# Third exponent buffer for the edge ELU pass, and the count inversion spread over all six pair slots of a turn

A Trainium2 kernel in raw Bass, reviewed for correctness before it was run.

## The reference

~~~python
import numpy as np
import jax
import jax.numpy as jnp
def _softmax(x, axis=-1):
    return jax.nn.softmax(x, axis=axis)
def _gelu(x):
    return jax.nn.gelu(x, approximate=True)
def _silu(x):
    return jax.nn.silu(x)
def _sigmoid(x):
    return jax.nn.sigmoid(x)
def _layernorm(x, axis=-1, eps=1e-05):
    m = jnp.mean(x, axis=axis, keepdims=True)
    v = jnp.var(x, axis=axis, keepdims=True)
    return (x - m) / jnp.sqrt(v + eps)
def _scatter_add(tgt, idx, src, axis=0):
    return tgt.at[idx].add(src)
def _segment_sum(src, seg, n):
    return jax.ops.segment_sum(src, seg, n)
kernel_name = 'mk_gnn_preln_d1_gnn_r8_573406'
def setup_inputs(seed: int=0):
    np.random.seed(seed)
    _w = jnp.asarray
    def _rec_inputs():
        import jax
        import jax.numpy as jnp
        _gk = jax.random.key(seed)
        x = -0.000202 + 1 * jax.random.normal(jax.random.fold_in(_gk, 1), (6250, 128), jnp.float32)
        src = jax.random.randint(jax.random.fold_in(_gk, 2), (200000,), 0, 6250, jnp.int32)
        dst = jnp.minimum((6250 * jax.random.uniform(jax.random.fold_in(_gk, 3), (200000,)) ** 2.0).astype(jnp.int32), 49999)
        _o = jnp.argsort(dst, stable=True)
        src = src[_o]
        dst = dst[_o]
        edge_attr_128 = -5.16925e-05 + 1.00005 * jax.random.normal(jax.random.fold_in(_gk, 12), (200000, 128), jnp.float32)
        return (x, src, dst, edge_attr_128)
    x, src, dst, edge_attr_128 = _rec_inputs()
    def _L0_gnn_setup():
        import jax, jax.numpy as jnp
        import numpy as np
        C = 128
        N_NODES = 6250
        N_EDGES = 100000
        BN_EPS = 1e-05
        def batchnorm(h, w, b):
            mu = jnp.mean(h, axis=0)
            var = jnp.mean((h - mu) ** 2, axis=0)
            return (h - mu) * jax.lax.rsqrt(var + BN_EPS) * w + b
        key = jax.random.key(seed)
        ks = jax.random.split(key, 10)
        lim1 = 1.0 / np.sqrt(2 * C)
        lim2 = 1.0 / np.sqrt(2 * C)
        return {'x': jax.random.normal(ks[0], (N_NODES, C), dtype=jnp.float32), 'edge_index': jax.random.randint(ks[1], (2, N_EDGES), 0, N_NODES), 'edge_attr': jax.random.normal(ks[2], (N_EDGES, C), dtype=jnp.float32), 'u': jax.random.normal(ks[3], (256, C), dtype=jnp.float32), 'batch': jax.random.randint(ks[4], (N_NODES,), 0, 256), 'w1': jax.random.uniform(ks[5], (C, 2 * C), jnp.float32, -lim1, lim1), 'b1': jax.random.uniform(ks[6], (C,), jnp.float32, -lim1, lim1), 'bn1_w': jnp.ones((C,), jnp.float32), 'bn1_b': jnp.zeros((C,), jnp.float32), 'w2': jax.random.uniform(ks[7], (C, 2 * C), jnp.float32, -lim2, lim2), 'b2': jax.random.uniform(ks[8], (C,), jnp.float32, -lim2, lim2), 'bn2_w': jnp.ones((C,), jnp.float32), 'bn2_b': jnp.zeros((C,), jnp.float32)}
    _L0_gnn_all = _L0_gnn_setup()
    _L0_gnn_in = {k: v for k, v in _L0_gnn_all.items() if k in ('u', 'w1', 'b1', 'bn1_w', 'bn1_b', 'w2', 'b2', 'bn2_w', 'bn2_b')}
    del _L0_gnn_all
    return {'x': x, 'src': src, 'dst': dst, 'edge_attr_128': edge_attr_128, 'L0_gnn_u': _L0_gnn_in['u'], 'L0_gnn_w1': _L0_gnn_in['w1'], 'L0_gnn_b1': _L0_gnn_in['b1'], 'L0_gnn_bn1_w': _L0_gnn_in['bn1_w'], 'L0_gnn_bn1_b': _L0_gnn_in['bn1_b'], 'L0_gnn_w2': _L0_gnn_in['w2'], 'L0_gnn_b2': _L0_gnn_in['b2'], 'L0_gnn_bn2_w': _L0_gnn_in['bn2_w'], 'L0_gnn_bn2_b': _L0_gnn_in['bn2_b']}
def reference(x, src, dst, edge_attr_128, L0_gnn_u, L0_gnn_w1, L0_gnn_b1, L0_gnn_bn1_w, L0_gnn_bn1_b, L0_gnn_w2, L0_gnn_b2, L0_gnn_bn2_w, L0_gnn_bn2_b):
    import jax
    import jax.numpy as jnp
    def _L0_gnn_ref(x, edge_index, edge_attr, u, batch, w1, b1, bn1_w, bn1_b, w2, b2, bn2_w, bn2_b):
        import jax, jax.numpy as jnp
        import numpy as np
        C = 128
        N_NODES = 6250
        N_EDGES = 100000
        BN_EPS = 1e-05
        def batchnorm(h, w, b):
            mu = jnp.mean(h, axis=0)
            var = jnp.mean((h - mu) ** 2, axis=0)
            return (h - mu) * jax.lax.rsqrt(var + BN_EPS) * w + b
        row, col = (edge_index[0], edge_index[1])
        n = x.shape[0]
        h = jnp.concatenate([x[row], edge_attr], axis=1)
        h = h @ w1.T + b1
        h = jax.nn.elu(batchnorm(h, bn1_w, bn1_b))
        s = jax.ops.segment_sum(h, col, num_segments=n)
        cnt = jax.ops.segment_sum(jnp.ones((h.shape[0],), h.dtype), col, num_segments=n)
        agg = s / jnp.maximum(cnt, 1.0)[:, None]
        out = jnp.concatenate([x, agg], axis=1) @ w2.T + b2
        return jax.nn.elu(batchnorm(out, bn2_w, bn2_b))
    edge_index = jnp.stack([src, dst])
    batch0 = jnp.zeros((6250,), jnp.int32)
    h = jnp.maximum(_layernorm(x, axis=-1), 0.0)
    x = x + _L0_gnn_ref(h, edge_index, edge_attr_128, L0_gnn_u, batch0, L0_gnn_w1, L0_gnn_b1, L0_gnn_bn1_w, L0_gnn_bn1_b, L0_gnn_w2, L0_gnn_b2, L0_gnn_bn2_w, L0_gnn_bn2_b)
    return x
_drawn_inputs = setup_inputs
def setup_inputs(seed=0):
    import zlib
    import numpy as np
    out = dict(_drawn_inputs(seed))
    spreads = {'L0_gnn_bn1_w': (1.0, 0.586),
     'L0_gnn_bn1_b': (0.0, 0.8),
     'L0_gnn_bn2_w': (1.0, 0.2),
     'L0_gnn_bn2_b': (0.0, 0.1)}
    factors = {'L0_gnn_b1': 8.0, 'L0_gnn_b2': 8.0}
    for name, (base, spread) in spreads.items():
        noise = np.random.default_rng([zlib.crc32(name.encode()), seed]).standard_normal(out[name].shape)
        drawn = base * np.exp(spread * noise) if base else spread * noise
        out[name] = jnp.asarray(drawn.astype(out[name].dtype))
    for name, factor in factors.items():
        out[name] = (out[name] * factor).astype(out[name].dtype)
    return out
~~~

## The kernel before

This version passed the check below.

Parts that the change does not touch are left out, as marked.

~~~python
from contextlib import ExitStack
import concourse.bass as bass
from concourse import mybir
F32 = mybir.dt.float32
BF16 = mybir.dt.bfloat16
I32 = mybir.dt.int32
U32 = mybir.dt.uint32
ALU = mybir.AluOpType
ACT = mybir.ActivationFunctionType
AX_X = mybir.AxisListType.X
ds = bass.ds
P = 128
K = 4
GE = P * K
U = 12
H = 3
CU = U // H
EB = 6
NPS = 3
PU = U // 2
WIN = 48
WARM = 96
BANK = 512
LN_EPS = 1e-5
BN_EPS = 1e-5
LT = 7
def wait(eng, sem, value):
    if isinstance(value, int) and value <= 0:
        return
    eng.wait_ge(sem, value)
def norm(it, s, unroll):
    return it + s // unroll, s % unroll
def exists(it):
    return not (isinstance(it, int) and it < 0)
def gnn_kernel(nc, x, src, dst, edge_attr, w1, b1, bn1_w, bn1_b, w2, b2, bn2_w, bn2_b, out):
    N, C = x.shape
    E = edge_attr.shape[0]
    assert C == P
    NT = -(-N // P)
    NP = NT * P
    N_LAST = N - (NT - 1) * P
    LTURNS = NT // LT
    assert LTURNS * LT == NT
    FULL = E // GE
    TURNS = FULL // U
    SHORT = FULL - TURNS * U
    assert TURNS >= 3 and SHORT == EB and FULL % H == 0
    TAIL_ROWS = (E - FULL * GE) // K
    assert 0 < TAIL_ROWS < P and FULL * GE + TAIL_ROWS * K == E
    GROUPS = FULL + 1
    BLK = -(-GROUPS // P)
    B_ROWS = FULL - (BLK - 1) * P
    TAIL_E = TAIL_ROWS * K
    TAIL = (TURNS, SHORT)
    CHUNKS = FULL // H
    SWIN = BANK
    NWIN = -(-N // SWIN)
    TABLE = max(NWIN * SWIN, N + WIN)
    COLS = -(-N // (TURNS - 1))
    assert COLS * (TURNS - 1) <= TABLE and COLS <= GROUPS * K
    CH = BANK
    CHF = N // CH
    U3 = 2
    TURNS3 = CHF // U3
    assert TURNS3 * U3 == CHF and TURNS3 >= 3
    CH_TAIL = N - CHF * CH
    assert CH_TAIL <= P
    p_dram = nc.dram_tensor("p_table", [NP, C], F32, kind="Internal").ap()
    z_dram = nc.dram_tensor("z_edges", [CHUNKS + 1, P, H * GE], F32, kind="Internal").ap()
    base_dram = nc.dram_tensor("base_row_dram", [BLK * P], I32, kind="Internal").ap()
    with ExitStack() as ctx:
        def sb(name, shape, dt=F32):
            return ctx.enter_context(nc.sbuf_tensor(name, shape, dt))
        def sem(name):
            return ctx.enter_context(nc.semaphore(name))
        ps = ctx.enter_context(nc.psum_tensor("ps", [P, 8, BANK], F32))
        ident = sb("ident", [P, P])
        ones_bf = sb("ones_bf", [P, P], BF16)
        minus_half = sb("minus_half", [P, LT])
        minus_one = sb("minus_one", [P, LT])
        ln_eps = sb("ln_eps", [P, LT])
# ... lines 82 to 88 left out
        hT = sb("hT", [P, NP])
        agg = sb("agg", [P, 2, TABLE])
        agg_flat = agg[:, :, :].rearrange("p a n -> p (a n)")
        src_idx = sb("src_idx", [P, GROUPS, K], I32)
        rel_dst = sb("rel_dst", [P, GROUPS, K])
        abs_dst = sb("abs_dst", [P, GROUPS, K])
        base_row = sb("base_row", [1, BLK * P], I32)
        flag = sb("flag", [1, 1], I32)
        IB = BLK * GE
        assert 5 * IB <= 2 * TABLE
        raw = [agg_flat[:, i * IB:(i + 1) * IB] for i in range(5)]
        src_raw = raw[0].bitcast(I32).rearrange("p (j e) -> p j e", j=BLK)
        dst_raw = raw[1].bitcast(I32).rearrange("p (j e) -> p j e", j=BLK)
        src_f, dst_f, rel_f = [r.rearrange("p (j e) -> p j e", j=BLK) for r in raw[2:5]]
        dmin = sb("dmin", [P, BLK])
        dmax = sb("dmax", [P, BLK])
        dspan = sb("dspan", [P, BLK])
        dspan1 = sb("dspan1", [P, 1])
        span_all = sb("span_all", [1, 1])
        base_i = sb("base_i", [P, BLK], I32)
        edge_buf = sb("edge_buf", [P, 2 * EB + U + 4, GE])
        e_buf = edge_buf[:, 0:EB, :]
        z_buf = edge_buf[:, EB:2 * EB, :]
        g_buf = edge_buf[:, 2 * EB:2 * EB + U, :]
        t_buf = edge_buf[:, 2 * EB + U:, :]
        zi_buf = edge_buf[:, 0:U, :]
        f_buf = g_buf[:, 0:6, :]
        m_buf = g_buf[:, 6:12, :]
        x_buf = t_buf
        idx_now = sb("idx_now", [P, U, K], I32)
        hot_bf = sb("hot_bf", [P, NPS, K, WIN], BF16)
        one_hot = sb("one_hot", [P, NPS, 2, K, WARM])
        win_sum = sb("win_sum", [P, 2, 2, WIN])
        stats = sb("stats", [P, GROUPS, 6])
        inverse = src_idx[:, :, :].rearrange("p g k -> p (g k)").bitcast(F32)[:, 0:COLS]
        bn_mv = sb("bn_mv", [P, 2])
        bn_k = sb("bn_k", [P, 5])
        stats2 = sb("stats2", [P, CHF + 1, 6])
        bn2_mv = sb("bn2_mv", [P, 2])
        bn2_k = sb("bn2_k", [P, 5])
        h_st = e_buf[:, 0:2, :].rearrange("p a b -> p (a b)")[:, 0:LT * P]
        hT_st = e_buf[:, 2:4, :].rearrange("p a b -> p (a b)")[:, 0:LT * P]
        p_st = e_buf[:, 4:6, :].rearrange("p a b -> p (a b)")[:, 0:LT * P]
        ln_st = g_buf[:, 0, 0:NT * 6].rearrange("p (t f) -> p t f", f=6)
        ln_mv = g_buf[:, 1, 0:NT * 2].rearrange("p (t f) -> p t f", f=2)
        rstd, ln_bias = [g_buf[:, 2, i * NT:(i + 1) * NT] for i in range(2)]
        x_cleared = sem("x_cleared")
        x_first = sem("x_first")
        x_second = sem("x_second")
        x_in = sem("x_in")
        w_in = sem("w_in")
        vec_in = sem("vec_in")
        idx_cleared = sem("idx_cleared")
        src_in = sem("src_in")
        dst_in = sem("dst_in")
        ident_zero = sem("ident_zero")
# ... lines 145 to 186 left out
        lin_ready = sem("lin_ready")
        elu_ready = sem("elu_ready")
        elu_turned = sem("elu_turned")
        elu_edges = sem("elu_edges")
# ... lines 191 to 204 left out
        slow_added = sem("slow_added")
        cnt_step = sem("cnt_step")
        ratio_ready = sem("ratio_ready")
        mean_ready = sem("mean_ready")
# ... lines 209 to 217 left out
        res_out = [sem(f"res_out{s}") for s in range(U3)]
        e_full = edge_attr[0:FULL * GE, :].rearrange("(g p k) c -> p g (k c)", p=P, k=K)
        e_tail = edge_attr[FULL * GE:E, :].rearrange("(p k) c -> p (k c)", k=K)
        out_full = out[0:CHF * CH, :].rearrange("(n t p) c -> p n t c", p=P, t=CH // P)
        def count(it, s):
            return it * U + s
        edge_bank = [ps[:, b, :] for b in range(NPS)]
        z_bank = [ps[:, NPS + b, :] for b in range(NPS)]
        win_bank = [ps[:, 6 + b, :] for b in range(2)]
        def uses(it, s, depth):
# ... lines 228 to 237 left out
        def load_indices(eng, raw_idx, ids, landed):
            b0 = (BLK - 1) * P * GE
            eng.dma_start(raw_idx[:, 0:BLK - 1, :], ids[0:b0].rearrange("(j g e) -> g j e", g=P, e=GE)).then_inc(landed, 16)
            eng.dma_start(raw_idx[0:B_ROWS, BLK - 1, :], ids[b0:FULL * GE].rearrange("(g e) -> g e", e=GE)).then_inc(landed, 16)
            eng.dma_start(raw_idx[B_ROWS:B_ROWS + 1, BLK - 1, 0:TAIL_E],
                          ids[FULL * GE:E].rearrange("(g e) -> g e", g=1)).then_inc(landed, 16)
            eng.dma_start(raw_idx[B_ROWS:B_ROWS + 1, BLK - 1, TAIL_E:GE],
                          ids[FULL * GE:FULL * GE + GE - TAIL_E].rearrange("(g e) -> g e", g=1)).then_inc(landed, 16)
        def node_chunks(eng, step):
            for s in range(U3):
                step(0, s, CH)
# ... lines 249 to 254 left out
        def _(sp):
# ... lines 256 to 277 left out
            def load_edges(it, c):
                n = count(it, c * H)
                half = c % 2
                wait(sp, e_turned, n - EB + H)
                sp.dma_start(e_buf[:, half * H:(half + 1) * H, :], e_full[:, ds(n, H), :]).then_inc(e_in[half], 16)
            def store_z(it, c):
                half = c % 2
                wait(sp, z_saved, count(it, c * H + H))
                sp.dma_start(z_dram[ds(it * CU + c, 1), :, :].rearrange("n p f -> (n p) f"),
                             z_buf[:, half * H:(half + 1) * H, :].rearrange("p a b -> p (a b)")).then_inc(z_out[half], 16)
            def turn_b(it, groups, base_step=False):
                for c in range(groups // H):
# ... lines 290 to 305 left out
            for c in range(n_tail - 2, n_tail):
                store_z(TURNS, c)
            sp.wait_ge(z_saved, GROUPS)
            sp.dma_start(z_dram[CHUNKS, :, 0:TAIL_E], z_buf[:, 0, 0:TAIL_E]).then_inc(z_out[0], 16)
            sp.wait_ge(e_turned, GROUPS)
            sp.wait_ge(z_out[0], 16 * (CHUNKS // 2 + 1))
            sp.wait_ge(z_out[1], 16 * (CHUNKS // 2))
            def load_z(it, c):
                if isinstance(it, int) and it == 0 and c == 2:
                    sp.wait_ge(z_counted, GROUPS)
                wait(sp, elu_ready, (it - 1) * PU + -(-(c * H + H) // 2))
                sp.dma_start(zi_buf[:, c * H:(c + 1) * H, :].rearrange("p a b -> p (a b)"),
                             z_dram[ds(it * CU + c, 1), :, :].rearrange("n p f -> (n p) f")).then_inc(z_in[c], 16)
# ... lines 319 to 323 left out
            with sp.If(wide < WIN):
                edge_turns(sp, turn_c)
                sp.wait_ge(elu_ready, (TURNS - 1) * PU + -(-(SHORT + 1) // 2))
                sp.dma_start(zi_buf[:, SHORT, 0:TAIL_E], z_dram[CHUNKS, :, 0:TAIL_E]).then_inc(z_in[SHORT // H], 16)
            with sp.Else():
                sp.wait_ge(z_counted, GROUPS)
                with sp.Fori(0, CHUNKS) as n:
                    for s in range(H):
                        sp.wait_ge(slow_elu, n * H + s + 1)
                        sp.dma_start(e_buf[:, 0, :], z_dram[ds(n, 1), :, s * GE:(s + 1) * GE].rearrange("n p f -> (n p) f")).then_inc(slow_in, 16)
                sp.wait_ge(slow_elu, FULL + 1)
                sp.dma_start(e_buf[:, 0, 0:TAIL_E], z_dram[CHUNKS, :, 0:TAIL_E]).then_inc(slow_in, 16)
# ... lines 336 to 347 left out
        def _(pool):
# ... lines 349 to 371 left out
            def take_indices(it, c, n):
                for s in range(c * H, c * H + H):
                    wait(pool, g_in[s], 16 * K * it)
                pool.tensor_copy(idx_now[:, c * H:c * H + n, :], src_idx[:, ds(count(it, c * H), n), :]).then_inc(idx_copied, 1)
            def gather(s, rows):
                for k in range(K):
# ... lines 378 to 382 left out
            def turn_b(it, groups):
                for c in range(groups // H):
                    pool.wait_ge(idx_copied, it * CU + c + 1)
                    wait(pool, z_ready, count(it - 1, c * H + H))
                    if isinstance(it, int) and it == TURNS and c == groups // H - 1:
                        take_indices(TURNS, c + 1, 1)
                    else:
                        take_indices(*norm(it, c + 1, CU), H)
                    for s in range(c * H, c * H + H):
# ... lines 392 to 402 left out
            pool.tensor_tensor(bn_k[:, 0:1], bn_k[:, 0:1], minus_half[:, 0:1], ALU.pow).then_inc(bn_root, 1)
            def line(it, q, groups, cols):
                m = it * PU + q
                for c in sorted({2 * q // H, (2 * q + groups - 1) // H}):
                    pool.wait_ge(z_in[c], 16 * (it + 1))
                wait(pool, elu_turned, m - NPS + 1)
            def line_now(it, q, groups, cols):
                f = q % NPS * 2
                pool.tensor_scalar(f_buf[:, f:f + 2, :].rearrange("p a b -> p (a b)")[:, 0:cols],
                                   zi_buf[:, 2 * q:2 * q + 2, :].rearrange("p a b -> p (a b)")[:, 0:cols],
                                   bn_k[:, 1:2], bn_k[:, 4:5], ALU.mult, ALU.add).then_inc(lin_ready, 1)
            def add_window(it, s):
                n = count(it, s)
                base = pool.value_load(base_row[0:1, ds(n, 1)], min_val=0, max_val=N - 1)
                wait(pool, win_copied, it * PU + s // 2 + 1)
                wait(pool, win_added, n)
                table = agg[:, 0, ds(base, WIN)]
                pool.tensor_tensor(table, table, win_sum[:, s // 2 % 2, s % 2, :], ALU.add).then_inc(win_added, 1)
            def turn_c(it, groups):
                for q in range(groups // 2):
                    after, slot = norm(it, q + 2, PU)
                    following = (after, slot, 2, 2 * GE)
                    if isinstance(it, int) and it == TURNS and slot == SHORT // 2:
                        following = (TURNS, slot, 1, TAIL_E)
                    ends = isinstance(it, int) and it == TURNS and slot > SHORT // 2
                    if not ends:
                        line(*following)
                    for s in range(2 * q - 4, 2 * q - 2):
                        before, slot = norm(it, s, U)
                        if exists(before):
                            add_window(before, slot)
                    if not ends:
                        line_now(*following)
            pool.wait_ge(flag_ready, 1)
            pool.wait_ge(base_in, 16)
            pool.wait_ge(bn1_ready, 1)
            wide = pool.value_load(flag[0:1, 0:1], min_val=0, max_val=N)
            with pool.If(wide < WIN):
                pool.wait_ge(z_ready, GROUPS)
                for q in range(2):
                    line(0, q, 2, 2 * GE)
                    line_now(0, q, 2, 2 * GE)
                edge_turns(pool, turn_c)
                for s in range(SHORT - 4, SHORT + 1):
                    add_window(*norm(TURNS, s, U))
                pool.wait_ge(win_added, GROUPS)
            with pool.Else():
                pool.wait_ge(slow_added, GROUPS * NWIN + 1)
            pool.wait_ge(cnt_step, 4 * (TURNS - 1))
            def ratio(it, s, cols):
                n = it * U3 + s
                cs = ds(n * CH, cols)
                wait(pool, mean_ready, n - 1)
                pool.tensor_tensor(z_buf[:, 4 + s, 0:cols], agg[:, 0, cs], agg[:, 1, cs], ALU.mult).then_inc(ratio_ready, 1)
            node_chunks(pool, ratio)
            pool.wait_ge(bn_step, 6)
            pool.tensor_scalar(bn2_k[:, 0:1], bn2_mv[:, 1:2], BN_EPS, None, ALU.add).then_inc(bn_root, 1)
            pool.wait_ge(bn_root, 3)
            pool.tensor_tensor(bn2_k[:, 0:1], bn2_k[:, 0:1], minus_half[:, 0:1], ALU.pow).then_inc(bn_root, 1)
        @block.tensor
        def _(pe):
            pe.wait_ge(consts_ready, 6)
            pe.wait_ge(w_in, 32)
            for i, w in enumerate((w1_sb, w2_sb)):
                for j in range(2):
                    last = pe.transpose(ps[:, 6, (2 * i + j) * C:(2 * i + j + 1) * C], w[:, j * C:(j + 1) * C], ident[:, :])
            last.then_inc(w_turned, 1)
            def turn_indices(what, ready, value, first):
                pe.wait_ge(ready, value)
                for n in range(first, first + BLK):
# ... lines 473 to 476 left out
                    for k in range(K):
                        last = pe.transpose(ps[:, 7 - n % 2, k * P:(k + 1) * P], what[:, n - first, k:GE:K], ident[:, :])
                    last.then_inc(idx_turned, 1)
            turn_indices(src_f, idx_float, 1, 0)
# ... lines 481 to 502 left out
            def turn_edges(it, s, rows):
                n = count(it, s)
                if s % H == 0:
                    pe.wait_ge(e_in[s // H % 2], 16 * (uses(it, s, EB) + 1))
                wait(pe, eT_ready, n - NPS + 1)
                for k in range(K):
                    last = pe.transpose(edge_bank[s % NPS][:, k * rows:(k + 1) * rows],
                                        e_buf[0:rows, s % EB, k * C:(k + 1) * C], ident[0:rows, 0:rows])
                last.then_inc(e_turned, 1)
            def product(it, s, rows):
                n = count(it, s)
                bank = z_bank[s % NPS]
                pe.wait_ge(eT_ready, n + 1)
                wait(pe, z_saved, n - NPS + 1)
                pe.matmul(bank[:, 0:K * rows], wT[:, 1, :], t_buf[:, s % NPS, 0:K * rows], start=True, stop=False)
                pe.wait_ge(g_in[s], 16 * K * (it + 1))
                for k in range(K):
# ... lines 520 to 522 left out
            def window_counts(it, s, rows):
# ... lines 524 to 526 left out
                for k in range(K):
                    last = pe.matmul(win_bank[s % 2][:, 0:WIN], ones_bf[0:rows, :], hot_bf[0:rows, s % NPS, k, :],
                                     start=(k == 0), stop=(k == K - 1))
                last.then_inc(cnt_ready, 1)
            def turn_b(it, groups):
                for s in range(groups):
                    if isinstance(it, int) and it == TURNS and s == groups - 1:
                        turn_edges(*TAIL, TAIL_ROWS)
                    else:
                        turn_edges(*norm(it, s + 1, U), P)
                    window_counts(it, s, P)
# ... lines 538 to 541 left out
            product(*TAIL, TAIL_ROWS)
            pe.wait_ge(z_saved, GROUPS)
            pe.wait_ge(cnt_added, GROUPS + 1)
            pair_bank = [ps[:, 2 * b:2 * b + 2, :] for b in range(2)]
            def turn_elu(it, q, groups, rows):
                m = it * PU + q
                f = q % NPS * 2
                pe.wait_ge(elu_ready, m + 1)
                wait(pe, elu_edges, m - 2 + 1)
                for g in range(groups):
# ... lines 552 to 555 left out
            def windows(it, q, groups, rows):
                m = it * PU + q
                pe.wait_ge(elu_edges, m + 1)
                pe.wait_ge(hot_ready, m + 1)
# ... lines 560 to 578 left out
            with pe.Else():
                def slow_group(n, rows):
# ... lines 581 to 585 left out
                    with pe.Fori(0, NWIN) as w:
                        pe.wait_ge(slow_edges, n + 1)
                        step = n * NWIN + w
                        pe.wait_ge(slow_hot, step + 1)
                        pe.wait_ge(slow_added, step + 1)
                        hot = z_buf[0:rows, 2:2 + K, :]
                        for k in range(K):
# ... lines 593 to 601 left out
            def node_product(it, s, cols):
# ... lines 603 to 606 left out
                pe.matmul(edge_bank[s][:, 0:cols], wT[:, 2, :], hT[:, cs], start=True, stop=False)
                pe.matmul(edge_bank[s][:, 0:cols], wT[:, 3, :], t_buf[:, s, 0:cols], start=False, stop=True).then_inc(y_ready, 1)
            def turn_nodes(it, s, cols):
                n = it * U3 + s
                pe.wait_ge(yelu_ready, n + 1)
                wait(pe, res_ready, n - 1)
                for t in range(-(-cols // P)):
                    rows = min(P, cols - t * P)
                    last = pe.transpose(z_bank[s][0:rows, t * C:(t + 1) * C], g_buf[:, 2 + s, t * P:t * P + rows], ident[:, :])
                last.then_inc(yelu_turned, 1)
# ... lines 617 to 619 left out
        def _(act):
# ... lines 621 to 623 left out
            def keep_indices(kept, first):
                for n in range(first, first + BLK):
                    j = n - first
                    act.wait_ge(idx_turned, n + 1)
                    size = min(P, GROUPS - j * P)
                    act.activation(kept[:, j * P:j * P + size, :].rearrange("p g k -> p k g"),
                                   ps[:, 7 - n % 2, :].rearrange("p (k g) -> p k g", k=K)[:, :, 0:size], ACT.Copy).then_inc(idx_kept, 1)
            keep_indices(src_idx, 0)
            tr_bank = ps[:, 0:2, :].rearrange("p a b -> p (a b)")
            def rectify(it):
# ... lines 634 to 649 left out
            def keep_eT(it, s, rows):
                n = count(it, s)
                act.wait_ge(e_turned, n + 1)
                wait(act, z_ready, n - NPS + 1)
                act.activation(t_buf[:, s % NPS, 0:K * rows], edge_bank[s % NPS][:, 0:K * rows], ACT.Copy).then_inc(eT_ready, 1)
            def keep_z(it, s, rows):
                n = count(it, s)
                act.wait_ge(z_ready, n + 1)
                if s % H == 0:
                    wait(act, z_out[s // H % 2], 16 * uses(it, s, EB))
                wait(act, z_counted, n - EB + 1)
                act.activation(z_buf[:, s % EB, 0:K * rows], z_bank[s % NPS][:, 0:K * rows], ACT.Copy).then_inc(z_saved, 1)
            def turn_b(it, groups):
                for s in range(groups):
                    keep_eT(it, s, P)
                    before, slot = norm(it, s - 1, U)
                    if exists(before):
                        keep_z(before, slot, P)
            edge_turns(act, turn_b)
            keep_eT(*TAIL, TAIL_ROWS)
            keep_z(TURNS, SHORT - 1, P)
            keep_z(*TAIL, TAIL_ROWS)
            def exponent(it, q, groups, cols):
                m = it * PU + q
                for c in sorted({2 * q // H, (2 * q + groups - 1) // H}):
                    act.wait_ge(z_in[c], 16 * (it + 1))
                wait(act, elu_ready, m - 2 + 1)
                x = q % 2 * 2
                act.activation(x_buf[:, x:x + 2, :].rearrange("p a b -> p (a b)")[:, 0:cols],
                               zi_buf[:, 2 * q:2 * q + 2, :].rearrange("p a b -> p (a b)")[:, 0:cols], ACT.Exp,
                               bias=bn_k[:, 3:4], scale=bn_k[:, 1:2]).then_inc(exp_ready, 1)
            def keep_elu(it, q, groups, rows):
                m = it * PU + q
                act.wait_ge(elu_turned, m + 1)
                wait(act, win_ready, m - NPS + 1)
                f = q % NPS * 2
                b = q % 2 * 2
                act.activation(m_buf[0:rows, f:f + groups, :], ps[0:rows, b:b + groups, :], ACT.Copy).then_inc(elu_edges, 1)
            def turn_c(it, groups):
                for q in range(groups // 2):
                    if isinstance(it, int) and it == TURNS and q == SHORT // 2 - 1:
                        exponent(TURNS, SHORT // 2, 1, TAIL_E)
                    else:
                        exponent(*norm(it, q + 1, PU), 2, 2 * GE)
                    before, slot = norm(it, q - 1, PU)
                    if exists(before):
                        keep_elu(before, slot, 2, P)
            act.wait_ge(flag_ready, 1)
            wide = act.value_load(flag[0:1, 0:1], min_val=0, max_val=N)
            act.wait_ge(bn1_ready, 1)
            with act.If(wide < WIN):
                act.wait_ge(z_ready, GROUPS)
                exponent(0, 0, 2, 2 * GE)
                edge_turns(act, turn_c)
                keep_elu(TURNS, SHORT // 2 - 1, 2, P)
                keep_elu(TURNS, SHORT // 2, 1, TAIL_ROWS)
            with act.Else():
                def slow_group(n, rows):
                    act.wait_ge(slow_in, 16 * (n + 1))
                    act.activation(t_buf[:, 0, 0:K * rows], e_buf[:, 0, 0:K * rows], ACT.Exp,
                                   bias=bn_k[:, 3:4], scale=bn_k[:, 1:2]).then_inc(slow_exp, 1)
                    act.wait_ge(slow_turned, n + 2)
# ... lines 712 to 720 left out
            def node_exponent(it, s, cols):
                n = it * U3 + s
                wait(act, yelu_turned, n - 1)
                act.activation(t_buf[:, s, 0:cols], hT[:, ds(n * CH, cols)], ACT.Exp,
                               bias=bn2_k[:, 3:4], scale=bn2_k[:, 1:2]).then_inc(yexp_ready, 1)
                act.activation(g_buf[:, 2 + s, 0:cols], hT[:, ds(n * CH, cols)], ACT.Identity,
# ... lines 727 to 731 left out
        def _(dve):
# ... lines 733 to 753 left out
            AHEAD = 3
# ... lines 755 to 766 left out
            dve.wait_ge(idx_float, 2)
            dve.tensor_reduce(dmin[:, :], dst_f, AX_X, ALU.min).then_inc(dminmax, 1)
            dve.tensor_reduce(dmax[:, :], dst_f, AX_X, ALU.max).then_inc(dminmax, 1)
            dve.wait_ge(dminmax, 2)
# ... lines 771 to 795 left out
            def count_hot(it, s, rows):
                n = count(it, s)
                wait(dve, cnt_ready, n - NPS + 1)
                hot(hot_bf[0:rows, s % NPS, :, :], n, 1, rows).then_inc(cnt_hot, 1)
            def add_counts(it, s):
                n = count(it, s)
# ... lines 802 to 815 left out
            add_counts(TURNS, SHORT - 1)
            statistics(TURNS, SHORT - 1, P)
            add_counts(*TAIL)
            statistics(*TAIL, TAIL_ROWS)
            def bn_constants(mv, k, weight, bias, first, root):
                dve.wait_ge(bn_root, root)
                dve.tensor_tensor(k[:, 1:2], k[:, 0:1], weight, ALU.mult).then_inc(bn_step, 1)
                dve.wait_ge(bn_step, first + 1)
                dve.tensor_tensor(k[:, 2:3], mv[:, 0:1], k[:, 1:2], ALU.mult).then_inc(bn_step, 1)
                dve.wait_ge(bn_step, first + 2)
                dve.tensor_tensor(k[:, 3:4], bias, k[:, 2:3], ALU.subtract).then_inc(bn_step, 1)
                dve.wait_ge(bn_step, first + 3)
                dve.tensor_scalar(k[:, 4:5], k[:, 3:4], 1.0, None, ALU.add).then_inc(bn_step, 1)
                dve.wait_ge(bn_step, first + 4)
            dve.wait_ge(z_counted, GROUPS)
            dve.bn_aggr(bn_mv[:, :], stats[:, :, :].rearrange("p n f -> p (n f)")).then_inc(bn_step, 1)
            bn_constants(bn_mv, bn_k, vecs[:, 0:1], vecs[:, 1:2], 1, 2)
            dve.engine_nop().then_inc(bn1_ready, 1)
            def elu(it, q, cols):
                m = it * PU + q
                f = q % NPS * 2
                x = q % 2 * 2
                line = f_buf[:, f:f + 2, :].rearrange("p a b -> p (a b)")[:, 0:cols]
                dve.wait_ge(lin_ready, m + 1)
                dve.wait_ge(exp_ready, m + 1)
                dve.scalar_tensor_tensor(out=line, in0=x_buf[:, x:x + 2, :].rearrange("p a b -> p (a b)")[:, 0:cols],
                                         scalar=1.0, in1=line, op0=ALU.min, op1=ALU.max).then_inc(elu_ready, 1)
            def sum_hot(it, q, groups, rows):
                m = it * PU + q
                wait(dve, win_ready, m - NPS + 1)
                hot(one_hot[0:rows, q % NPS, 0:groups, :, 0:WIN].rearrange("p g k w -> p (g k) w"),
                    count(it, 2 * q), groups, rows).then_inc(hot_ready, 1)
            def copy_windows(it, q, groups):
                m = it * PU + q
                dve.wait_ge(win_ready, m + 1)
                wait(dve, win_added, 2 * (m - 1))
                b = 4 + q % 2 * 2
                dve.tensor_copy(win_sum[:, q % 2, 0:groups, :], ps[:, b:b + groups, 0:WIN]).then_inc(win_copied, 1)
            def invert_counts(n, step):
                now = agg[:, 1, ds(n * COLS, COLS)]
                if step > 0:
                    dve.wait_ge(cnt_step, 4 * n + step)
                if step == 0:
                    dve.tensor_scalar(inverse[:, :], now, 1.0, None, ALU.max).then_inc(cnt_step, 1)
                elif step < 3:
                    half = inverse[:, 0:COLS // 2] if step == 1 else inverse[:, COLS // 2:COLS]
                    dve.reciprocal(half, half).then_inc(cnt_step, 1)
                else:
                    dve.scalar_tensor_tensor(out=now, in0=now, scalar=1.0, in1=inverse[:, :], op0=ALU.min, op1=ALU.mult).then_inc(cnt_step, 1)
            def turn_c(it, groups):
                if not isinstance(it, int):
                    dve.wait_ge(cnt_added, GROUPS + 1)
                for q in range(groups // 2):
                    elu(it, q, 2 * GE)
                    before, slot = norm(it, q - 2, PU)
                    if exists(before):
                        copy_windows(before, slot, 2)
                    sum_hot(it, q, 2, P)
                    if not isinstance(it, int) and q < 4:
                        invert_counts(it - 1, q)
            wide = dve.value_load(flag[0:1, 0:1], min_val=0, max_val=N)
            with dve.If(wide < WIN):
                edge_turns(dve, turn_c)
                elu(TURNS, SHORT // 2, TAIL_E)
                copy_windows(TURNS, SHORT // 2 - 2, 2)
                sum_hot(TURNS, SHORT // 2, 1, TAIL_ROWS)
                copy_windows(TURNS, SHORT // 2 - 1, 2)
                copy_windows(TURNS, SHORT // 2, 1)
            with dve.Else():
                for ahead in (slow_elu, slow_turned, slow_win):
                    dve.engine_nop().then_inc(ahead, 1)
                dve.wait_ge(cnt_added, GROUPS + 1)
                dve.memset(agg[:, 1, :], 0.0).then_inc(slow_added, 1)
                dve.wait_ge(slow_added, 1)
                def slow_group(n, rows):
                    line = z_buf[:, 0, 0:K * rows]
                    now = one_hot[:, 0, 0, 0, 0:K]
                    dve.wait_ge(slow_in, 16 * (n + 1))
                    dve.wait_ge(slow_turned, n + 1)
                    dve.tensor_scalar(line, e_buf[:, 0, 0:K * rows], bn_k[:, 1:2], bn_k[:, 4:5], ALU.mult, ALU.add).then_inc(slow_lin, 1)
                    dve.wait_ge(slow_lin, n + 1)
                    dve.wait_ge(slow_exp, n + 1)
                    dve.scalar_tensor_tensor(out=line, in0=t_buf[:, 0, 0:K * rows], scalar=1.0, in1=line,
                                             op0=ALU.min, op1=ALU.max).then_inc(slow_elu, 1)
                    dve.tensor_copy(now, abs_dst[:, ds(n, 1), :].rearrange("p n k -> p (n k)")).then_inc(slow_dst, 1)
                    with dve.Fori(0, NWIN) as w:
                        step = n * NWIN + w
                        dve.wait_ge(slow_dst, n * (NWIN + 1) + w + 1)
                        dve.wait_ge(slow_win, step + 1)
                        for k in range(K):
                            last = dve.tensor_scalar(z_buf[:, 2 + k, :], iota[:, :], now[:, k:k + 1], None, ALU.is_equal)
                        last.then_inc(slow_hot, 1)
                        dve.wait_ge(slow_hot, step + 1)
                        dve.tensor_scalar(now, now, float(SWIN), None, ALU.subtract).then_inc(slow_dst, 1)
                        dve.wait_ge(slow_win, step + 2)
                        table = agg[:, :, ds(w * SWIN, SWIN)]
                        dve.tensor_tensor(table, table, ps[:, 6:8, :], ALU.add).then_inc(slow_added, 1)
                        dve.wait_ge(slow_added, step + 2)
                with dve.Fori(0, FULL) as n:
                    slow_group(n, P)
                slow_group(FULL, TAIL_ROWS)
                with dve.Fori(0, TURNS - 1) as n:
                    for step in range(4):
                        invert_counts(n, step)
            def mean(it, s, cols):
                n = it * U3 + s
                dve.wait_ge(ratio_ready, n + 1)
                wait(dve, y_ready, n - 1)
                dve.scalar_tensor_tensor(out=t_buf[:, s, 0:cols], in0=agg[:, 1, ds(n * CH, cols)], scalar=0.0,
                                         in1=z_buf[:, 4 + s, 0:cols], op0=ALU.is_gt, op1=ALU.subtract).then_inc(mean_ready, 1)
            def node_statistics(it, s, cols):
                n = it * U3 + s
                dve.wait_ge(y_kept, n + 1)
                dve.bn_stats(stats2[:, ds(n, 1), :].rearrange("p n f -> p (n f)"), hT[:, ds(n * CH, cols)]).then_inc(y_counted, 1)
            def node_elu(it, s, cols):
                n = it * U3 + s
                line = g_buf[:, 2 + s, 0:cols]
                dve.wait_ge(ylin_ready, n + 1)
                dve.wait_ge(yexp_ready, n + 1)
                dve.scalar_tensor_tensor(out=line, in0=t_buf[:, s, 0:cols], scalar=1.0, in1=line,
                                         op0=ALU.min, op1=ALU.max).then_inc(yelu_ready, 1)
            def residual(it, s, cols):
                n = it * U3 + s
                tiles = -(-cols // P)
                rows = min(P, cols)
                dve.wait_ge(yelu_turned, n + 1)
                wait(dve, res_out[s], 16 * it)
# ... lines 943 to 962 left out
_INS = ["x", "src", "dst", "edge_attr_128", "L0_gnn_w1", "L0_gnn_b1", "L0_gnn_bn1_w", "L0_gnn_bn1_b",
        "L0_gnn_w2", "L0_gnn_b2", "L0_gnn_bn2_w", "L0_gnn_bn2_b"]
def kernel(**inputs):
# ... lines 966 to 971 left out
    for name in _INS:
        a = _np.ascontiguousarray(inputs[name])
        arrays[f"in_{name}"] = a
        args.append(nc.dram_tensor(f"in_{name}", a.shape, _mybir.dt.from_np(a.dtype), kind="ExternalInput").ap())
    shape = inputs["x"].shape
    args.append(nc.dram_tensor("out_0", shape, _mybir.dt.float32, kind="ExternalOutput").ap())
# ... lines 978 to 981 left out
~~~

## The change

The second edge pass (exp, ELU, window sums) should let ScalarE run three pairs ahead of VectorE instead of two. A third `x_buf` slot is placed in the memory of `src_idx`, which is dead once the gathers are done, and `inverse` moves behind it. The inversion of the neighbour counts is cut into six smaller VectorE steps per turn, with four quarter reciprocals instead of two halves, so that every pair slot carries a similar extra load.

~~~diff
--- before.py
+++ after.py
@@ -56,9 +56,9 @@
     SWIN = BANK
     NWIN = -(-N // SWIN)
     TABLE = max(NWIN * SWIN, N + WIN)
     COLS = -(-N // (TURNS - 1))
-    assert COLS * (TURNS - 1) <= TABLE and COLS <= GROUPS * K
+    assert COLS * (TURNS - 1) <= TABLE and 2 * GE + COLS <= GROUPS * K
     CH = BANK
     CHF = N // CH
     U3 = 2
     TURNS3 = CHF // U3
@@ -113,15 +113,16 @@
         t_buf = edge_buf[:, 2 * EB + U:, :]
         zi_buf = edge_buf[:, 0:U, :]
         f_buf = g_buf[:, 0:6, :]
         m_buf = g_buf[:, 6:12, :]
-        x_buf = t_buf
         idx_now = sb("idx_now", [P, U, K], I32)
         hot_bf = sb("hot_bf", [P, NPS, K, WIN], BF16)
         one_hot = sb("one_hot", [P, NPS, 2, K, WARM])
         win_sum = sb("win_sum", [P, 2, 2, WIN])
         stats = sb("stats", [P, GROUPS, 6])
-        inverse = src_idx[:, :, :].rearrange("p g k -> p (g k)").bitcast(F32)[:, 0:COLS]
+        src_space = src_idx[:, :, :].rearrange("p g k -> p (g k)").bitcast(F32)
+        x_buf = [t_buf[:, b:b + 2, :].rearrange("p a b -> p (a b)") for b in (0, 2)] + [src_space[:, 0:2 * GE]]
+        inverse = src_space[:, 2 * GE:2 * GE + COLS]
         bn_mv = sb("bn_mv", [P, 2])
         bn_k = sb("bn_k", [P, 5])
         stats2 = sb("stats2", [P, CHF + 1, 6])
         bn2_mv = sb("bn2_mv", [P, 2])
@@ -447,9 +448,9 @@
                     add_window(*norm(TURNS, s, U))
                 pool.wait_ge(win_added, GROUPS)
             with pool.Else():
                 pool.wait_ge(slow_added, GROUPS * NWIN + 1)
-            pool.wait_ge(cnt_step, 4 * (TURNS - 1))
+            pool.wait_ge(cnt_step, PU * (TURNS - 1))
             def ratio(it, s, cols):
                 n = it * U3 + s
                 cs = ds(n * CH, cols)
                 wait(pool, mean_ready, n - 1)
@@ -672,11 +673,10 @@
             def exponent(it, q, groups, cols):
                 m = it * PU + q
                 for c in sorted({2 * q // H, (2 * q + groups - 1) // H}):
                     act.wait_ge(z_in[c], 16 * (it + 1))
-                wait(act, elu_ready, m - 2 + 1)
-                x = q % 2 * 2
-                act.activation(x_buf[:, x:x + 2, :].rearrange("p a b -> p (a b)")[:, 0:cols],
+                wait(act, elu_ready, m - NPS + 1)
+                act.activation(x_buf[q % NPS][:, 0:cols],
                                zi_buf[:, 2 * q:2 * q + 2, :].rearrange("p a b -> p (a b)")[:, 0:cols], ACT.Exp,
                                bias=bn_k[:, 3:4], scale=bn_k[:, 1:2]).then_inc(exp_ready, 1)
             def keep_elu(it, q, groups, rows):
                 m = it * PU + q
@@ -833,13 +833,12 @@
             dve.engine_nop().then_inc(bn1_ready, 1)
             def elu(it, q, cols):
                 m = it * PU + q
                 f = q % NPS * 2
-                x = q % 2 * 2
                 line = f_buf[:, f:f + 2, :].rearrange("p a b -> p (a b)")[:, 0:cols]
                 dve.wait_ge(lin_ready, m + 1)
                 dve.wait_ge(exp_ready, m + 1)
-                dve.scalar_tensor_tensor(out=line, in0=x_buf[:, x:x + 2, :].rearrange("p a b -> p (a b)")[:, 0:cols],
+                dve.scalar_tensor_tensor(out=line, in0=x_buf[q % NPS][:, 0:cols],
                                          scalar=1.0, in1=line, op0=ALU.min, op1=ALU.max).then_inc(elu_ready, 1)
             def sum_hot(it, q, groups, rows):
                 m = it * PU + q
                 wait(dve, win_ready, m - NPS + 1)
@@ -853,14 +852,15 @@
                 dve.tensor_copy(win_sum[:, q % 2, 0:groups, :], ps[:, b:b + groups, 0:WIN]).then_inc(win_copied, 1)
             def invert_counts(n, step):
                 now = agg[:, 1, ds(n * COLS, COLS)]
                 if step > 0:
-                    dve.wait_ge(cnt_step, 4 * n + step)
+                    dve.wait_ge(cnt_step, PU * n + step)
                 if step == 0:
                     dve.tensor_scalar(inverse[:, :], now, 1.0, None, ALU.max).then_inc(cnt_step, 1)
-                elif step < 3:
-                    half = inverse[:, 0:COLS // 2] if step == 1 else inverse[:, COLS // 2:COLS]
-                    dve.reciprocal(half, half).then_inc(cnt_step, 1)
+                elif step < PU - 1:
+                    part = -(-COLS // (PU - 2))
+                    part = inverse[:, (step - 1) * part:min(step * part, COLS)]
+                    dve.reciprocal(part, part).then_inc(cnt_step, 1)
                 else:
                     dve.scalar_tensor_tensor(out=now, in0=now, scalar=1.0, in1=inverse[:, :], op0=ALU.min, op1=ALU.mult).then_inc(cnt_step, 1)
             def turn_c(it, groups):
                 if not isinstance(it, int):
@@ -870,9 +870,9 @@
                     before, slot = norm(it, q - 2, PU)
                     if exists(before):
                         copy_windows(before, slot, 2)
                     sum_hot(it, q, 2, P)
-                    if not isinstance(it, int) and q < 4:
+                    if not isinstance(it, int):
                         invert_counts(it - 1, q)
             wide = dve.value_load(flag[0:1, 0:1], min_val=0, max_val=N)
             with dve.If(wide < WIN):
                 edge_turns(dve, turn_c)
@@ -914,9 +914,9 @@
                 with dve.Fori(0, FULL) as n:
                     slow_group(n, P)
                 slow_group(FULL, TAIL_ROWS)
                 with dve.Fori(0, TURNS - 1) as n:
-                    for step in range(4):
+                    for step in range(PU):
                         invert_counts(n, step)
             def mean(it, s, cols):
                 n = it * U3 + s
                 dve.wait_ge(ratio_ready, n + 1)
~~~

## The check

The check is the build for the chip, then a run in the instruction-level simulator with its race detector on. The run must end, and the outputs must be finite and agree with the reference within bounds. The ways it can end:

A. it passes
B. a data race: two accesses to the same memory (SBUF, PSUM or DRAM) that nothing orders, a PSUM bank conflict among them
C. a semaphore race: a wait that different increments can meet, or an increment or clear that is not ordered with a wait and can change what the wait sees
D. deadlock or hang: instructions wait on each other for ever, whether the build finds the cycle, the simulator stops, or the run times out
E. NaN or inf turns up in an output or on the way
F. wrong values: finite, but they differ from the reference by more than the check allows
G. a read of memory that was never written or still holds another tile's data, or an access out of bounds
H. the build refuses the kernel: no space, an operand or instruction that the hardware rules do not allow, or a check of the builder such as low-precision accumulation
I. the chip stops the program with an error

## The review, before the run

Numbers used: FULL=390, TURNS=32, SHORT=6, GROUPS=391, PU=6, NPS=3, COLS=202, TAIL_E=320.

**Third exponent slot in `src_idx`.** `src_space` has 391*4 = 1564 words. `x_buf[2]` takes 0:1024 and `inverse` takes 1024:1226, so they are disjoint and in bounds, as the new assert says. The earlier readers of `src_idx` are Pool's `take_indices` copies. Each copy raises `idx_copied`, Pool waits on that before it gathers, PE waits on `g_in[s]`, and the last product raises `z_ready`. ScalarE passes `act.wait_ge(z_ready, GROUPS)` before any exponent, so its first write to slot 2 (m=2, which has no `elu_ready` wait) is ordered. VectorE reaches `inverse` after `dve.wait_ge(z_counted, GROUPS)`, which lies behind the same products. Later phases, as far as shown, do not read `src_idx`.

**Slot rotation.** The index is `q % NPS`. PU=6 is a multiple of 3, so this equals m % 3 across turns. The tail pair is q=3, m=195, slot 0 on both engines. Exponent m overwrites what elu m-3 read, and elu m-3 leaves `elu_ready` at m-2. The new wait is `m - NPS + 1` = m-2, which is exact. Every slot is written by ScalarE before VectorE passes `exp_ready >= m+1`, so there is no uninitialised read.

**What the old, tighter wait also protected.** ScalarE's other writes in this pass go to `m_buf`, guarded by `win_ready`. `load_z` waits on `elu_ready`, which implies that both exp and line have read `zi_buf`. Nothing else leaned on the two-deep distance. Relaxing a wait adds no dependency cycle.

**`cnt_step` counts.** The runtime turns 1..31 give n=0..30, with six increments each, 186 in all. Pool waits for `PU * (TURNS - 1)` = 186. Step k waits for 6n+k, which is the total after the k earlier steps of that turn. The wide path loops `range(PU)` and also reaches 186. Only VectorE increments this semaphore, so no other increment can meet the wait.

**Quarter reciprocals.** The part size is ceil(202/4) = 51, giving 0:51, 51:102, 102:153 and 153:202. All columns are covered once. Step 5 waits for all four. The arithmetic per element is unchanged, and zero counts still become max(cnt,1) before the reciprocal.

**Least trusted place: `inverse` across turns.** Step 5 of turn n reads `inverse` at q=5. Step 0 of the next turn overwrites it at q=0, and `if step > 0` gives step 0 no wait. Before, the reader was step 3 at q=3. The later elu at q=4 fed PE, and `copy_windows` of slot 4 waited on that result ahead of the next step 0, so a semaphore chain happened to cover the pair.

That chain is gone. The waits between the two are `cnt_added` for the finished counts, `lin_ready`, `exp_ready`, `win_ready` and `win_added` for pairs no later than (it, 4), plus the new pair's inputs, and none of them depends on step 5. What remains is VectorE program order: a later write after an earlier read on one in-order engine, with an elu, a window copy and a one-hot between them.

The Trainium skill's page on the Vector engine measures stale data for a same-engine read after write, which is a different direction. The later write likely cannot reach the words before the earlier instruction has streamed them. No read-after-write or write-after-write is open here: step 0 reads a fresh column range of `agg`, and step 5 waited for all the reciprocals. The remaining risk is a detector that wants a semaphore even for this direction. The wide path's wait on `slow_hot` before `now` is decremented is a hint that it might. The wide path already had the same back-to-back pattern in the inversion loop, but these inputs should not take it: the sparsest groups span about 32 nodes, against WIN=48.

**Other points.** No PSUM bank or matmul flag changes. Dtypes are fp32 through the existing bitcast. All `x_buf` uses shown were converted to list indexing.

Chances: A 0.62, B 0.29, C 0.01, D 0.02, E 0.01, F 0.02, G 0.01, H 0.02, I 0.00.

Forecast: A.

## The result

The version failed with a data race.

~~~text
RaceCondition: Single-core race (core 0)
WRITE(src_idx) without proper synchronization with prior op READ(src_idx) which is DVE instruction #1348, but this WRITE is only synchronized with DVE instructions through #1345.
Prior Instruction I-4958 : DVE TensorScalarPtr wait:S[cnt_step]>=R[DVE_tmp_4809] out=[dt.float32@agg_set:R[DVE_tmp_4837][[13312, 128], [1, 202]]] in=[dt.float32@agg_set:R[DVE_tmp_4837][[13312, 128], [1, 202]], 1, dt.float32@src_idx_set+1024:[[1564, 128], [1, 202]]] op0=AluOpType.min reverse0=False op1=AluOpType.mult reverse1=False apply_transpose=False is_tensor_scalar_addr=False is_scalar_tensor_tensor=True is_tensor_tensor_scan=False negate_second_output=False  update:S[cnt_step]++1
Current Instruction I-4830 : DVE TensorScalarPtr out=[dt.float32@src_idx_set+1024:[[1564, 128], [1, 202]]] in=[dt.float32@agg_set:R[DVE_tmp_4837][[13312, 128], [1, 202]], 1] op0=AluOpType.max reverse0=False op1=AluOpType.bypass reverse1=False apply_transpose=False is_tensor_scalar_addr=False is_scalar_tensor_tensor=False is_tensor_tensor_scan=False negate_second_output=False  update:S[cnt_step]++1
~~~

## The repair

A later version passed the same check. Against the failing version:

~~~diff
--- before.py
+++ after.py
@@ -443,19 +443,19 @@
                 for q in range(2):
                     line(0, q, 2, 2 * GE)
                     line_now(0, q, 2, 2 * GE)
                 edge_turns(pool, turn_c)
                 for s in range(SHORT - 4, SHORT + 1):
                     add_window(*norm(TURNS, s, U))
                 pool.wait_ge(win_added, GROUPS)
             with pool.Else():
                 pool.wait_ge(slow_added, GROUPS * NWIN + 1)
-            pool.wait_ge(cnt_step, PU * (TURNS - 1))
+            pool.wait_ge(cnt_step, PU * (TURNS - 1) + 1)
             def ratio(it, s, cols):
                 n = it * U3 + s
                 cs = ds(n * CH, cols)
                 wait(pool, mean_ready, n - 1)
                 pool.tensor_tensor(z_buf[:, 4 + s, 0:cols], agg[:, 0, cs], agg[:, 1, cs], ALU.mult).then_inc(ratio_ready, 1)
             node_chunks(pool, ratio)
             pool.wait_ge(bn_step, 6)
             pool.tensor_scalar(bn2_k[:, 0:1], bn2_mv[:, 1:2], BN_EPS, None, ALU.add).then_inc(bn_root, 1)
             pool.wait_ge(bn_root, 3)
@@ -846,20 +846,19 @@
                     count(it, 2 * q), groups, rows).then_inc(hot_ready, 1)
             def copy_windows(it, q, groups):
                 m = it * PU + q
                 dve.wait_ge(win_ready, m + 1)
                 wait(dve, win_added, 2 * (m - 1))
                 b = 4 + q % 2 * 2
                 dve.tensor_copy(win_sum[:, q % 2, 0:groups, :], ps[:, b:b + groups, 0:WIN]).then_inc(win_copied, 1)
             def invert_counts(n, step):
                 now = agg[:, 1, ds(n * COLS, COLS)]
-                if step > 0:
-                    dve.wait_ge(cnt_step, PU * n + step)
+                dve.wait_ge(cnt_step, PU * n + step + 1)
                 if step == 0:
                     dve.tensor_scalar(inverse[:, :], now, 1.0, None, ALU.max).then_inc(cnt_step, 1)
                 elif step < PU - 1:
                     part = -(-COLS // (PU - 2))
                     part = inverse[:, (step - 1) * part:min(step * part, COLS)]
                     dve.reciprocal(part, part).then_inc(cnt_step, 1)
                 else:
                     dve.scalar_tensor_tensor(out=now, in0=now, scalar=1.0, in1=inverse[:, :], op0=ALU.min, op1=ALU.mult).then_inc(cnt_step, 1)
             def turn_c(it, groups):
@@ -867,18 +866,19 @@
                     dve.wait_ge(cnt_added, GROUPS + 1)
                 for q in range(groups // 2):
                     elu(it, q, 2 * GE)
                     before, slot = norm(it, q - 2, PU)
                     if exists(before):
                         copy_windows(before, slot, 2)
                     sum_hot(it, q, 2, P)
                     if not isinstance(it, int):
                         invert_counts(it - 1, q)
+            dve.engine_nop().then_inc(cnt_step, 1)
             wide = dve.value_load(flag[0:1, 0:1], min_val=0, max_val=N)
             with dve.If(wide < WIN):
                 edge_turns(dve, turn_c)
                 elu(TURNS, SHORT // 2, TAIL_E)
                 copy_windows(TURNS, SHORT // 2 - 2, 2)
                 sum_hot(TURNS, SHORT // 2, 1, TAIL_ROWS)
                 copy_windows(TURNS, SHORT // 2 - 1, 2)
                 copy_windows(TURNS, SHORT // 2, 1)
             with dve.Else():
~~~

## Which parts matter

Each of these was run through the same check:

- only the part of the repair at lines 452 to 452 (from `pool.wait_ge(cnt_step, PU * (TURNS - 1))`) of the failing version: failed with a data race, as before
- only the part of the repair at lines 855 to 856 (from `if step > 0:`) of the failing version: deadlocked ("DeadlockException: Deadlock detected! / simulate(): machine quiescent with 5 timeline(s) still parked — deadlock: /   core 0 I-1171: parked on SemWait { wait: SyncWait { sync_type: semaphore, id: 175, ant_name: Some("win_copied"), wait_mode: sem_ge_reg, wait_value: None, wait_reg: Some("Pool_tmp_1168") }, receive_overhead_ns: 8 }")
- only the part of the repair at lines 876 to 876 (from `wide = dve.value_load(flag[0:1, 0:1], min_val=0, max_val=N)`) of the failing version: failed with a data race ("RaceCondition: Single-core race (core 0) / READ(src_idx) without proper synchronization with prior op WRITE(src_idx) which is DVE instruction #1329, but this READ is only synchronized with DVE instructions through #1326. / Prior Instruction I-4831 : DVE TensorScalarPtr out=[dt.float32@src_idx_set+1024:[[1564, 128], [1, 202]]] in=[dt.float32@agg_set:R[DVE_tmp_4838][[13312, 128], [1, 202]], 1] op0=AluOpType.max reverse0=False op1=AluOpType.bypass reverse1=False apply_transpose=False is_tensor_scalar_addr=False is_scalar_tensor_tensor=False is_tensor_tensor")
- the repair without its part at lines 452 to 452 (from `pool.wait_ge(cnt_step, PU * (TURNS - 1))`) of the failing version: passed the check
- the repair without its part at lines 855 to 856 (from `if step > 0:`) of the failing version: failed with a data race ("RaceCondition: Single-core race (core 0) / READ(src_idx) without proper synchronization with prior op WRITE(src_idx) which is DVE instruction #1329, but this READ is only synchronized with DVE instructions through #1326. / Prior Instruction I-4831 : DVE TensorScalarPtr out=[dt.float32@src_idx_set+1024:[[1564, 128], [1, 202]]] in=[dt.float32@agg_set:R[DVE_tmp_4838][[13312, 128], [1, 202]], 1] op0=AluOpType.max reverse0=False op1=AluOpType.bypass reverse1=False apply_transpose=False is_tensor_scalar_addr=False is_scalar_tensor_tensor=False is_tensor_tensor")
- the repair without its part at lines 876 to 876 (from `wide = dve.value_load(flag[0:1, 0:1], min_val=0, max_val=N)`) of the failing version: deadlocked ("DeadlockException: Deadlock detected! / simulate(): machine quiescent with 5 timeline(s) still parked — deadlock: /   core 0 I-1171: parked on SemWait { wait: SyncWait { sync_type: semaphore, id: 175, ant_name: Some("win_copied"), wait_mode: sem_ge_reg, wait_value: None, wait_reg: Some("Pool_tmp_1168") }, receive_overhead_ns: 8 }")

## Why

The two instructions in the message are the last and first steps of `invert_counts`. The prior one, with `op0=AluOpType.min` and `op1=AluOpType.mult`, is the `else` branch: step 5, which reads `inverse` at `src_idx_set+1024`. The current one, with `op0=AluOpType.max`, is step 0, which overwrites the same 202 columns. Step 0 has no wait, because of `if step > 0:`. The race is therefore step 5 of one turn against step 0 of the next, a write after a read on VectorE.

The numbers fit four VectorE instructions per pair slot: elu, window copy, one-hot, inversion step. With step 5 as #1348, the elu of q=5 is #1345, the copy #1346 and the one-hot #1347. Step 0 of the next turn would be #1352. A run of the seed alone supports the spacing. There the step 0 write is #1329, or #1328 without the added `engine_nop`, and 1348 − 1328 = 20, which is five slots of four.

At q=0 of the next turn, `copy_windows` waits on `win_ready` for slot 4 of the previous turn. A limit of #1345 fits TensorE taking the q=5 ELU result before it finishes the slot 4 windows, but that order on TensorE is in omitted lines. Nothing VectorE waits on before step 0 depends on an instruction from #1348 onwards.

Before the change the reader was step 3 at q=3. The elu of q=4 came after it, and the same window wait covered it. Spreading four steps over six moved the reader past the last instruction which that chain reaches. The looser exponent wait is not the cause: the old `m - 2 + 1` reached only the elu of q=4.

The repair makes every step wait: `dve.wait_ge(cnt_step, PU * n + step + 1)`, with one `engine_nop` increment as seed. Step 0 of turn n needs 6n+1, which is the seed plus all 6n earlier steps, the previous step 5 included. This adds the missing order; it does not merely hide the report.

Both parts are needed, as the runs show:

- **New wait without the seed: deadlock.** Step 0 with n=0 waits for 1, and its own increment comes after that wait in VectorE's order. VectorE stops there. The parked `win_copied` wait on Pool fits this, since the later window copies never run.
- **Seed without the new wait: another race.** The old `PU * n + step` is then one too low, so step 1 can pass before step 0 is done. The report is a read of `src_idx` after the step 0 write.

The Pool line, now `PU * (TURNS - 1) + 1` = 187, has nothing to do with this failure. Alone it left the race, and the repair without it passed. It keeps the count exact after the seed. On the wide path 186 could be met before the last step 5 ends, though the ratios that read that step's columns, 6060 onwards, also wait on `mean_ready`, which VectorE's later `mean` raises. That path was not run: the parked `win_copied` wait belongs to the narrow one.

The evidence does not settle whether a wait of `PU * n + step` on every step, without a seed, would do. Not run.

## On a chip

Probably only the checker objects: VectorE's queue is strict FIFO, and by the count above an elu, a window copy and a one-hot stand between the read and the overwrite. The Trainium skill's page "VectorE: DVE Perf Modes" measures stale data for a same-engine read after write, and says that one intervening VectorE op removes it. It measures nothing for a write after a read, so harm or safety on a chip is not shown.

## The review in hindsight

The review found the exact pair, step 5 against the next step 0, and explained why the old chain had covered it. It then chose A.

What went wrong is the weight given to "What remains is VectorE program order: a later write after an earlier read on one in-order engine". The sentence is true, but it argues from what the hardware would do, whereas the check includes a race detector. The review named that risk and gave B 0.29, yet had nothing to show that the detector accepts program order for this direction.

The code pointed the other way. On the wide path, `dve.wait_ge(slow_hot, step + 1)` stands between VectorE's reads of `now` and VectorE's overwrite of it. The review called this "a hint that it might" and passed on.

The review rightly set aside "The wide path already had the same back-to-back pattern". The same sentence says that these inputs should not take that path, so the earlier pass proved nothing about it. Having written "That chain is gone" with no semaphore in its place, the review had grounds for B.

## What to carry to other kernels

When steps of a software-pipelined loop are moved or spread out, find the last reader of each scratch buffer and the next trip's first writer, and name the semaphore wait that joins them. Here the check reported a VectorE write after a VectorE read that rested on program order alone. A first step without a wait may have been covered by an unrelated chain, which a shift of two slots can remove. If a semaphore is seeded, shift every wait on it by the seed: here the seed alone opened a new race, and the shifted waits alone deadlocked.
